# A change to a kernel

A Trainium2 kernel in Tile for eight cores. Each change is traced through the code before it is run; then its result is given, and at the end why.

## The inputs

From the reference program:

~~~python
kernel_name = 'mk_seq_preln_d1_jaxref_r8_87dfdf'
~~~

The reference program's inputs, by name, type and shape, before any split over the cores:

~~~text
L0_attn_x: bfloat16 [4, 1024, 128]
L0_attn_ln_gamma: bfloat16 [128]
L0_attn_ln_beta: bfloat16 [128]
L0_attn_w_qkv: bfloat16 [128, 3072]
L0_attn_w_out: bfloat16 [1024, 128]
L0_attn_b_out: bfloat16 [128]
L0_ffn_w_gate: bfloat16 [352, 128]
L0_ffn_w_up: bfloat16 [352, 128]
L0_ffn_w_down: bfloat16 [128, 352]
~~~

## The kernel

This version passes the check below.

~~~python
import numpy as np
import concourse.bass as bass
import concourse.tile as tile
from concourse import mybir
from concourse.masks import make_identity
F32 = mybir.dt.float32
BF = mybir.dt.bfloat16
I32 = mybir.dt.int32
F16 = mybir.dt.float16
R = mybir.dt.float32r
SHIFT = 4.0
RL_MIN = 1e-5
RL_MAX = 20.0
ALU = mybir.AluOpType
ACT = mybir.ActivationFunctionType
AX = mybir.AxisListType
EPS = 1e-5
MAGIC = 1.5 * 2.0**22
BIAS = 1.0 - 2.0**-22
def input_shard_spec():
    return {}
def _rope_table():
    inv_freq = 1.0 / 10000.0 ** (np.arange(0, 64, 2, dtype=np.float64) / 64)
    tab = np.zeros((2, 128, 2, 512), np.float32)
    for half in range(2):
        pos = np.zeros(512)
        for j in range(4):
            pos[j * 128 : (j + 1) * 128] = half * 512 + 4 * np.arange(128) + j
        for part in range(128):
            ang = pos * inv_freq[part % 32]
            tab[half, part, 0] = np.cos(ang)
            tab[half, part, 1] = np.sin(ang) * (-1.0 if (part // 32) % 2 == 0 else 1.0)
    return tab.astype(np.float16)
def _rsqrt(nc, pool, var, n, tag):
    y = pool.tile([128, n], F32, name=f"rs_y_{tag}")
    a = pool.tile([128, n], F32, name=f"rs_a_{tag}")
    h = pool.tile([128, n], F32, name=f"rs_h_{tag}")
    nc.vector.tensor_scalar(y[:].bitcast(I32), var.bitcast(I32), -0.5, 1597463007.0, ALU.mult, ALU.add)
    nc.vector.tensor_scalar(h[:], var, -0.5, None, ALU.mult)
    yield "op"
    for _ in range(2):
        if n == 1:
            nc.vector.scalar_tensor_tensor(a[:], y[:], h[:], y[:], ALU.mult, ALU.mult)
        else:
            nc.vector.tensor_tensor(a[:], y[:], y[:], ALU.mult)
            yield "op"
            nc.vector.tensor_tensor(a[:], a[:], h[:], ALU.mult)
        yield "op"
        nc.vector.scalar_tensor_tensor(y[:], a[:], 1.5, y[:], ALU.add, ALU.mult)
        yield "op"
    return y
def _quant(nc, pool, src, dst, n, tag, eng=None, half=False, rest=("op",)):
    eng = eng or nc.vector
    c = 0.5 if half else 1.0
    nb = n // 16
    v3 = lambda ap: ap.rearrange("p (b k) -> p b k", k=16)
    am = pool.tile([128, nb], F32, name=f"q_am_{tag}")
    s = pool.tile([128, nb], F32, name=f"q_s_{tag}")
    sb = pool.tile([128, nb], F32, name=f"q_sb_{tag}")
    inv = pool.tile([128, nb], F32, name=f"q_i_{tag}")
    v = pool.tile([128, n], F32, name=f"q_v_{tag}")
    m = pool.tile([128, n], F32, name=f"q_m_{tag}")
    nc.vector.tensor_reduce(am[:], v3(src), AX.X, ALU.max, apply_absolute_value=True)
    yield "op"
    nc.vector.tensor_scalar(sb[:], am[:], 1.0 / (6.0 * BIAS), 1e-12 / (c * BIAS), ALU.mult, ALU.max)
    nc.gpsimd.tensor_scalar(s[:], am[:], c / 6.0, 1e-12, ALU.mult, ALU.max)
    yield "op"
    nc.vector.reciprocal(inv[:], sb[:])
    yield "op"
    bc = lambda t: t[:].unsqueeze(2).to_broadcast([128, nb, 16])
    eng.tensor_tensor(v3(v[:]), v3(src), bc(inv), ALU.mult)
    yield from rest
    nc.vector.tensor_scalar(m[:].bitcast(I32), v[:].bitcast(I32), 0x7F800000, None, ALU.bitwise_and)
    yield "op"
    nc.vector.tensor_scalar(m[:], m[:], 1.0, MAGIC, ALU.max, ALU.mult)
    yield "op"
    eng.tensor_tensor(v[:], v[:], m[:], ALU.add)
    yield from rest
    eng.tensor_tensor(v[:], v[:], m[:], ALU.subtract)
    yield from rest
    eng.tensor_tensor(v3(dst), v3(v[:]), bc(s), ALU.mult)
    yield from rest
def kernel(tc, ins, outs):
    nc = tc.nc
    x = ins["L0_attn_x"]
    wqkv = ins["L0_attn_w_qkv"]
    wout = ins["L0_attn_w_out"]
    out = outs[0]
    tab_d = nc.inline_tensor(_rope_table(), name="rope_tab")
    from contextlib import ExitStack
    with ExitStack() as es:
        cst = es.enter_context(tc.sbuf_pool(name="cst", bufs=1))
        wk = es.enter_context(tc.sbuf_pool(name="wk", bufs=2))
        ptp = es.enter_context(tc.sbuf_pool(name="ptp", bufs=6))
        fk = es.enter_context(tc.sbuf_pool(name="fk", bufs=3))
        psS = es.enter_context(tc.psum_pool(name="psS", bufs=2))
        psO = es.enter_context(tc.psum_pool(name="psO", bufs=1))
        psM = es.enter_context(tc.psum_pool(name="psM", bufs=2))
        nc.scalar.preload_act_table(ACT.Exp)
        pid = nc.sync.partition_id()
        hh = nc.sync.snap(pid % 2)
        bat = nc.sync.snap(pid // 2)
        oh = 1 - hh
        xr = x[:, :, :].rearrange("b (h p j) d -> b h p (j d)", h=2, p=128, j=4)
        xin = [cst.tile([128, 512], BF, name=f"xin{b}") for b in range(2)]
        tab = [cst.tile([128, 2, 512], F16, name=f"tab{b}") for b in range(2)]
        wsb = cst.tile([128, 3, 512], BF, name="wsb")
        wo = cst.tile([128, 4, 128], BF, name="wo")
        gam = cst.tile([128, 1], BF, name="gam")
        bet = cst.tile([128, 1], BF, name="bet")
        bo = cst.tile([1, 128], BF, name="bo")
        fw = cst.tile([128, 1120], BF, name="fw")
        nc.sync.dma_start(
            out=xin[0][:], in_=xr[bass.ds(bat, 1), bass.ds(oh, 1)].rearrange("o q p f -> p (o q f)")
        )
        wv4 = wqkv[:, :].rearrange("k (t h c) -> k t h c", t=3, h=2)
        nc.sync.dma_start(
            out=wsb[:], in_=wv4[:, :, bass.ds(hh, 1), :].rearrange("k t o c -> k t (o c)")
        )
        nc.sync.dma_start(out=tab[0][:], in_=tab_d[bass.ds(oh, 1)].rearrange("o p t f -> p (o t) f"))
        nc.sync.dma_start(
            out=xin[1][:], in_=xr[bass.ds(bat, 1), bass.ds(hh, 1)].rearrange("o q p f -> p (o q f)")
        )
        nc.sync.dma_start(out=tab[1][:], in_=tab_d[bass.ds(hh, 1)].rearrange("o p t f -> p (o t) f"))
        nc.sync.dma_start(
            out=wo[:],
            in_=wout[:, :].rearrange("(h c p) n -> p h c n", h=2, p=128)[:, bass.ds(hh, 1)].rearrange(
                "p o c n -> p (o c) n"
            ),
        )
        nc.scalar.dma_start(out=gam[:], in_=ins["L0_attn_ln_gamma"][:].unsqueeze(1))
        nc.scalar.dma_start(out=bet[:], in_=ins["L0_attn_ln_beta"][:].unsqueeze(1))
        ident = cst.tile([128, 128], F32, name="ident")
        make_identity(nc, ident[:])
        shift = cst.tile([128, 1], F32, name="shift")
        nc.gpsimd.memset(shift[:], -SHIFT)
        vaug = cst.tile([128, 8, 8, 65], F16, name="vaug")
        nc.gpsimd.memset(vaug[:, :, :, 64:65], 1.0)
        nc.gpsimd.memset(fw[96:128, :], 0.0)
        ones1 = cst.tile([1, 128], BF, name="ones1")
        nc.gpsimd.memset(ones1[:], 1.0)
        nc.sync.dma_start(out=bo[:], in_=ins["L0_attn_b_out"][:].unsqueeze(0))
        for i, nm in enumerate(("L0_ffn_w_gate", "L0_ffn_w_up")):
            w = ins[nm]
            base = i * 384
            nc.sync.dma_start(
                out=fw[:, base : base + 256].rearrange("p (c k) -> p c k", c=2),
                in_=w[0:256, :].rearrange("(c p) k -> p c k", p=128),
            )
            nc.sync.dma_start(out=fw[0:96, base + 256 : base + 384], in_=w[256:352, :])
        nc.sync.dma_start(out=fw[:, 768:1120], in_=ins["L0_ffn_w_down"][:, :])
        wr = cst.tile([128, 5, 512], R, name="wr")
        wor = cst.tile([128, 4, 128], R, name="wor")
        gamf = cst.tile([128, 2], F32, name="gamf")
        xnT = [cst.tile([128, 512], R, name=f"xnT{b}") for b in range(2)]
        def run(g):
            while True:
                try:
                    next(g)
                except StopIteration as e:
                    return e.value
        def ln_block(b):
            st = wk.tile([128, 4, 6], F32, name="ln_st")
            mv = wk.tile([128, 4, 2], F32, name="ln_mv")
            vv = wk.tile([128, 4], F32, name="ln_vv")
            for j in range(4):
                nc.vector.bn_stats(st[:, j], xin[b][:, j * 128 : (j + 1) * 128])
                yield "op"
            for j in range(4):
                nc.vector.bn_aggr(mv[:, j], st[:, j])
                yield "op"
            nc.vector.tensor_scalar(vv[:], mv[:, :, 1], 1.0 + EPS, EPS * EPS, ALU.mult, ALU.add)
            yield "op"
            rs = yield from _rsqrt(nc, wk, vv[:], 4, "ln")
            xh = wk.tile([128, 512], F32, name="xh")
            for j in range(4):
                nc.vector.tensor_scalar(
                    xh[:, j * 128 : (j + 1) * 128],
                    xin[b][:, j * 128 : (j + 1) * 128],
                    mv[:, j, 0:1],
                    rs[:, j : j + 1],
                    ALU.subtract,
                    ALU.mult,
                )
                yield "op"
            tp = psM.tile([128, 512], F32, name="m")
            for j in range(4):
                nc.tensor.transpose(tp[:, j * 128 : (j + 1) * 128], xh[:, j * 128 : (j + 1) * 128], ident[:])
            nc.vector.tensor_scalar(xnT[b][:], tp[:], gamf[:, 0:1], gamf[:, 1:2], ALU.mult, ALU.add)
        qT = [[cst.tile([128, 512], F16, name=f"qT{p}{b}") for b in range(2)] for p in range(4)]
        kT = [[cst.tile([128, 512], F16, name=f"kT{p}{b}") for b in range(2)] for p in range(4)]
        def rope(t, p, b, eng):
            dst = (qT if t == 0 else kT)[p][b]
            pa = psM.tile([128, 512], F32, name="m")
            nc.tensor.matmul(pa[:], wr[:, t, p * 128 : (p + 1) * 128], xnT[b][:], start=True, stop=True)
            pb = psM.tile([128, 512], F32, name="m")
            nc.tensor.matmul(pb[:], wr[:, 3 + t, p * 128 : (p + 1) * 128], xnT[b][:], start=True, stop=True)
            m1 = wk.tile([128, 512], F16, name="rp1")
            m2 = wk.tile([128, 512], F16, name="rp2")
            nc.vector.tensor_tensor(m1[:], pa[:], tab[b][:, 0], ALU.mult)
            yield "step"
            nc.vector.tensor_tensor(m2[:], pb[:], tab[b][:, 1], ALU.mult)
            eng.tensor_tensor(dst[:], m1[:], m2[:], ALU.add)
            yield "step"
        def vproj(kt, on_act=False):
            b, j = divmod(kt, 4)
            pv = psM.tile([128, 512], F32, name="m")
            nc.tensor.matmul(pv[:], xnT[b][:, j * 128 : (j + 1) * 128], wr[:, 2], start=True, stop=True)
            src = pv[:].rearrange("p (h d) -> p h d", d=64)
            if on_act:
                nc.scalar.copy(vaug[:, kt, :, 0:64], src)
            else:
                nc.vector.tensor_copy(vaug[:, kt, :, 0:64], src)
        rl_all = cst.tile([128, 64], F32, name="rl_all")
        ve_all = cst.tile([128, 4], F32, name="ve_all")
        rl_n = [0]
        send0 = cst.tile([128, 512], F32, name="send0")
        every0 = cst.tile([128, 8, 512], F32, name="every0")
        part = cst.tile([128, 512], F32, name="part")
        res = [cst.tile([128, 128], BF, name=f"res{q}") for q in range(4)]
        every = [cst.tile([128, 8, 128], BF, name=f"every{q+1}") for q in range(4)]
        wqT = cst.tile([128, 2, 352], R, name="wqT")
        wdT = cst.tile([128, 3, 128], R, name="wdT")
        xb = cst.tile([128, 512], F32, name="xb")
        on0 = cst.tile([128, 4, 4, 128], F32, name="on0")
        oT0 = cst.tile([128, 4, 4, 128], R, name="oT0")
        fq = cst.tile([128, 1120], F32, name="fq")
        def wconv(t):
            wsv = wsb[:, t].rearrange("p (h two f) -> p h two f", two=2, f=32)
            wrv = wr[:, 3 + t].rearrange("p (h two f) -> p h two f", two=2, f=32)
            nc.gpsimd.tensor_copy(wrv[:, :, 0], wsv[:, :, 1])
            nc.gpsimd.tensor_copy(wrv[:, :, 1], wsv[:, :, 0])
        G, V = nc.gpsimd, nc.vector
        def wtrans(i):
            tp = psM.tile([128, 384], F32, name="m")
            for c in range(3):
                w = 128 if (c < 2 or i < 2) else 96
                nc.tensor.transpose(
                    tp[0:w, c * 128 : (c + 1) * 128],
                    fq[:, i * 384 + c * 128 : i * 384 + c * 128 + w],
                    ident[:],
                )
            if i < 2:
                nc.vector.tensor_copy(wqT[:, i], tp[:, 0:352])
            else:
                nc.vector.tensor_copy(wdT[:, 0:2].rearrange("p c f -> p (c f)"), tp[:, 0:256])
                nc.vector.tensor_copy(wdT[0:96, 2], tp[0:96, 256:384])
        def norm(o, dst):
            rl = rl_all[:, rl_n[0] : rl_n[0] + 4]
            rl_n[0] += 4
            nc.vector.reciprocal(rl, o[:, :, 64])
            nc.vector.tensor_tensor(dst, o[:, :, 0:64], rl.unsqueeze(2).to_broadcast([128, 4, 64]), ALU.mult)
        def otr0(p):
            tp = psM.tile([128, 512], F32, name="m")
            for qt in range(4):
                nc.tensor.transpose(tp[:, qt * 128 : (qt + 1) * 128], on0[:, p, qt], ident[:])
            nc.vector.tensor_copy(oT0[:, p].rearrange("p q f -> p (q f)"), tp[:])
        def oproj0():
            po = psM.tile([128, 512], F32, name="m")
            for qt in range(4):
                for p in range(4):
                    nc.tensor.matmul(
                        po[:, qt * 128 : (qt + 1) * 128], oT0[:, p, qt], wor[:, p], start=(p == 0), stop=(p == 3)
                    )
            nc.vector.tensor_copy(send0[:], po[:])
        def exchange0():
            inc = cc.remote_dma_broadcast_einops(
                every0[:], send0[:], remote_sem=cc.sems[0], repeat="R p f -> S p R f"
            )
            cc.wait_inc(cc.sems[0], inc, acquire=[every0[:]])
            nc.sync.dma_start(
                out=part[:],
                in_=every0[:]
                .rearrange("p (b h) f -> p b h f", h=2)[:, bass.ds(bat, 1), bass.ds(oh, 1), :]
                .rearrange("p o q f -> p (o q f)"),
            )
        def emit_S(st):
            s = psS.tile([128, 2, 512], F32, name="s")
            if st[0] == 0:
                _, p, kt = st
                for h in range(2):
                    hs = slice(h * 64, h * 64 + 64)
                    nc.tensor.matmul(
                        s[:, h],
                        kT[p][kt // 4][hs, (kt % 4) * 128 : (kt % 4 + 1) * 128],
                        qT[p][0][hs, :],
                        start=True,
                        stop=True,
                    )
            else:
                _, qt, p, k4 = st
                for kk in range(4):
                    for h in range(2):
                        hs = slice(h * 64, h * 64 + 64)
                        nc.tensor.matmul(
                            s[:, h, kk * 128 : (kk + 1) * 128],
                            kT[p][k4][hs, kk * 128 : (kk + 1) * 128],
                            qT[p][1][hs, qt * 128 : (qt + 1) * 128],
                            start=True,
                            stop=True,
                        )
            return s
        cur = {}
        def emit_PV(st, pt):
            if st[0] == 0:
                _, p, kt = st
                if kt == 0:
                    cur["oa"] = [psO.tile([128, 4, 65], F32, name=f"o{i}") for i in range(2)]
                oa = cur["oa"]
                for qt in range(4):
                    for h in range(2):
                        nc.tensor.matmul(
                            oa[qt // 2][:, (qt % 2) * 2 + h],
                            pt[:, h, qt * 128 : (qt + 1) * 128],
                            vaug[:, kt, 2 * p + h],
                            start=(kt == 0 and qt % 2 == 0 and h == 0),
                            stop=(kt == 7),
                            skip_group_check=True,
                        )
                if kt == 7:
                    for i in range(2):
                        norm(oa[i], on0[:, p, 2 * i : 2 * i + 2].rearrange("p q (h d) -> p (q h) d", d=64))
                    gens.append(block0_out(p))
            else:
                _, qt, p, k4 = st
                pp = p % 2
                if pp == 0 and k4 == 0:
                    cur["o"] = psO.tile([128, 4, 65], F32, name=f"o{p // 2}")
                if p == 0 and k4 == 0:
                    cur["on"] = wk.tile([128, 8, 64], F32, name="on")
                o, on = cur["o"], cur["on"]
                for kk in range(4):
                    for h in range(2):
                        nc.tensor.matmul(
                            o[:, pp * 2 + h],
                            pt[:, h, kk * 128 : (kk + 1) * 128],
                            vaug[:, k4 * 4 + kk, 2 * p + h],
                            start=(pp == 0 and k4 == 0 and kk == 0 and h == 0),
                            stop=(k4 == 1 and kk == 3),
                            skip_group_check=True,
                        )
                if pp == 1 and k4 == 1:
                    norm(o, on[:, (p // 2) * 4 : (p // 2) * 4 + 4])
                    if p == 3:
                        gens.append(ffn(qt, on))
        def block0_out(p):
            yield "step"
            otr0(p)
            yield "step"
            if p == 3:
                oproj0()
                yield "step"
                exchange0()
                nc.gpsimd.tensor_tensor(xb[:], xin[1][:], part[:], ALU.add)
        def ffn(qt, on):
            eng = V if qt == 3 else G
            yield "step"
            tp = psM.tile([128, 512], F32, name="m")
            for p in range(4):
                nc.tensor.transpose(
                    tp[:, p * 128 : (p + 1) * 128],
                    on[:, 2 * p : 2 * p + 2].rearrange("p h d -> p (h d)"),
                    ident[:],
                )
            oT = fk.tile([128, 512], R, name="oT")
            nc.vector.tensor_copy(oT[:], tp[:])
            yield "step"
            po = psM.tile([128, 128], F32, name="m")
            nc.tensor.matmul(po[:], ones1[:], bo[:], start=True, stop=False)
            for p in range(4):
                nc.tensor.matmul(po[:], oT[:, p * 128 : (p + 1) * 128], wor[:, p], start=False, stop=(p == 3))
            x2 = fk.tile([128, 128], F32, name="x2")
            nc.vector.tensor_tensor(x2[:], po[:], xb[:, qt * 128 : (qt + 1) * 128], ALU.add)
            yield "op"
            st = fk.tile([128, 6], F32, name="f_st")
            mv = fk.tile([128, 2], F32, name="f_mv")
            ve = ve_all[:, qt : qt + 1]
            nc.vector.bn_stats(st[:], x2[:])
            yield "op"
            nc.vector.bn_aggr(mv[:], st[:])
            yield "op"
            nc.vector.tensor_scalar(ve, mv[:, 1:2], EPS, None, ALU.add)
            yield "op"
            rs = yield from _rsqrt(nc, fk, ve, 1, "f")
            z = fk.tile([128, 128], F32, name="z")
            nc.vector.tensor_scalar(z[:], x2[:], mv[:, 0:1], rs[:], ALU.subtract, ALU.mult)
            yield "op"
            zq = fk.tile([128, 128], F32, name="zq")
            yield from _quant(nc, fk, z[:], zq[:], 128, "z")
            yield "step"
            tp = psM.tile([128, 128], F32, name="m")
            nc.tensor.transpose(tp[:], zq[:], ident[:])
            zT = fk.tile([128, 128], R, name="zT")
            nc.vector.tensor_copy(zT[:], tp[:])
            yield "step"
            g = psM.tile([128, 352], F32, name="m")
            nc.tensor.matmul(g[:], zT[:], wqT[:, 0], start=True, stop=True)
            y = psM.tile([128, 352], F32, name="m")
            nc.tensor.matmul(y[:], zT[:], wqT[:, 1], start=True, stop=True)
            if qt < 3:
                yield "step"
            th = fk.tile([128, 352], F32, name="th")
            nc.scalar.activation(th[:], g[:], ACT.Tanh, scale=0.5)
            yield "step"
            h1 = fk.tile([128, 352], F32, name="h1")
            nc.vector.scalar_tensor_tensor(h1[:], th[:], 1.0, g[:], ALU.add, ALU.mult)
            yield "op"
            nc.vector.tensor_tensor(h1[:], h1[:], y[:], ALU.mult)
            yield "op"
            hq = fk.tile([128, 352], F32, name="hq")
            yield from _quant(nc, fk, h1[:], hq[:], 352, "h", eng, half=True, rest=("op",) if qt == 3 else ("step", "step"))
            yield "step"
            tp = psM.tile([128, 384], F32, name="m")
            for c in range(3):
                w = 128 if c < 2 else 96
                nc.tensor.transpose(tp[0:w, c * 128 : (c + 1) * 128], hq[:, c * 128 : c * 128 + w], ident[:])
            hT = fk.tile([128, 3, 128], R, name="hT")
            nc.vector.tensor_copy(hT[:, 0:2].rearrange("p c f -> p (c f)"), tp[:, 0:256])
            nc.vector.tensor_copy(hT[0:96, 2], tp[0:96, 256:384])
            yield "step"
            pd = psM.tile([128, 128], F32, name="m")
            for c in range(3):
                w = 128 if c < 2 else 96
                nc.tensor.matmul(pd[:], hT[0:w, c], wdT[0:w, c], start=(c == 0), stop=(c == 2))
            nc.vector.tensor_tensor(res[qt][:], pd[:], x2[:], ALU.add)
            yield "step"
            inc = cc.remote_dma_broadcast_einops(
                every[qt][:], res[qt][:], remote_sem=cc.sems[1 + qt], repeat="R p f -> S p R f"
            )
            cc.wait_inc(cc.sems[1 + qt], inc, acquire=[every[qt][:]])
            ov = out[:, :, :].rearrange("b (h p j) d -> j p (b h) d", h=2, p=128, j=4)
            nc.sync.dma_start(out=ov[qt], in_=every[qt][:])
        def background():
            for v in (4, 6):
                vproj(v)
                vproj(v + 1)
                yield "step"
            for p in range(1, 4):
                yield from rope(1, p, 0, G)
                yield from rope(0, p, 0, G)
                yield from rope(1, p, 1, G)
                if p > 1:
                    yield from rope(0, p - 2, 1, G)
                if p == 2:
                    nc.gpsimd.tensor_copy(wor[:], wo[:])
            yield from rope(0, 2, 1, G)
            yield from rope(0, 3, 1, G)
        def wquant():
            for _ in range(8):
                yield "step"
            for _ in _quant(nc, cst, fw[:], fq[:], 1120, "w", G, rest=("step",) * 4):
                yield "step"
            for i in range(3):
                wtrans(i)
                yield "step"
        gens = []
        def advance(nops):
            live = list(gens)
            for _ in range(nops):
                for g in list(live):
                    try:
                        if next(g) == "step":
                            live.remove(g)
                    except StopIteration:
                        live.remove(g)
                        gens.remove(g)
        cc = es.enter_context(
            tc.collective(
                replica_groups=[list(range(8))], shared_outs=[every0[:]] + [e[:] for e in every], sems=5
            )
        )
        ET = mybir.EngineType
        es.enter_context(tc.manual_schedule(engines={ET.PE, ET.Activation, ET.DVE, ET.Pool}))
        wz = cst.tile([128, 512], BF, name="wz")
        nc.vector.memset(wz[:], 0.0)
        def warm(k, t):
            for i in range(k):
                nc.tensor.matmul(t, wz[:, 0:128], wz[:], start=True, stop=True)
        wt = psO.tile([128, 512], F32, name="o0")
        warm(14, wt[:])
        nc.scalar.copy(wr[:, 1], wsb[:, 1])
        nc.scalar.copy(wr[:, 0], wsb[:, 0])
        nc.scalar.copy(wr[:, 2], wsb[:, 2])
        wconv(1)
        wconv(0)
        nc.vector.tensor_copy(gamf[:, 0:1], gam[:])
        nc.vector.tensor_copy(gamf[:, 1:2], bet[:])
        l1 = ln_block(1)
        for k, _ in enumerate(ln_block(0)):
            if 8 <= k < 16 and k % 2:
                next(l1)
        warm(4, wt[:])
        rk, rq = rope(1, 0, 0, V), rope(0, 0, 0, V)
        next(rk)
        vs = [psS.tile([128, 2, 512], F32, name="s") for _ in range(2)]
        for kt in range(4):
            nc.tensor.matmul(
                vs[kt // 2][:, kt % 2], xnT[0][:, kt * 128 : (kt + 1) * 128], wr[:, 2], start=True, stop=True
            )
        for i in range(2):
            nc.scalar.copy(
                vaug[:, 2 * i : 2 * i + 2, :, 0:64], vs[i][:].rearrange("p k (h d) -> p k h d", d=64)
            )
        for _ in range(3):
            next(l1)
        next(rk)
        for _ in range(2):
            next(l1)
        next(rq)
        for _ in range(2):
            next(l1)
        next(rq)
        steps = [(0, p, kt) for p in range(4) for kt in range(8)]
        steps += [(1, qt, p, k4) for qt in range(4) for p in range(4) for k4 in range(2)]
        n = len(steps)
        S = {0: emit_S(steps[0]), 1: emit_S(steps[1])}
        run(l1)
        run(rope(1, 0, 1, V))
        gens.append(background())
        gens.append(wquant())
        P = {}
        for i in range(n):
            P[i] = ptp.tile([128, 2, 512], F16, name="pt")
            nc.scalar.activation(P[i][:], S.pop(i)[:], ACT.Exp, scale=0.125, bias=-SHIFT)
            if i:
                emit_PV(steps[i - 1], P.pop(i - 1))
            advance(5)
            if i + 2 < n:
                S[i + 2] = emit_S(steps[i + 2])
        emit_PV(steps[n - 1], P.pop(n - 1))
        while gens:
            advance(1000)
~~~

## The check

Each version is built for the chip and then run in the instruction-level simulator with its race detector on. The run must end, and the outputs must be finite and agree with the reference within bounds. A version can fail by a data race, a semaphore race, a deadlock, NaN or inf, wrong values, a read of memory that it has not written, or a refusal by the build. The simulator fills memory that was never written with NaN and refuses most reads of bytes that still belong to an earlier tile. Tile gives a tile its slot at its first write; tiles of one tag take their slots in the order in which the code first writes them, while other ready work may be reordered; a deadlock over slots is found when the kernel is built.

## Change 1, to the kernel above

~~~diff
--- before.py
+++ after.py
@@ -37,20 +37,23 @@
     h = pool.tile([128, n], F32, name=f"rs_h_{tag}")
     nc.vector.tensor_scalar(y[:].bitcast(I32), var.bitcast(I32), -0.5, 1597463007.0, ALU.mult, ALU.add)
     nc.vector.tensor_scalar(h[:], var, -0.5, None, ALU.mult)
-    yield "op"
+    yield "V", 0.14
     for _ in range(2):
         if n == 1:
             nc.vector.scalar_tensor_tensor(a[:], y[:], h[:], y[:], ALU.mult, ALU.mult)
         else:
             nc.vector.tensor_tensor(a[:], y[:], y[:], ALU.mult)
-            yield "op"
+            yield "V", 0.07
             nc.vector.tensor_tensor(a[:], a[:], h[:], ALU.mult)
-        yield "op"
+        yield "V", 0.13
         nc.vector.scalar_tensor_tensor(y[:], a[:], 1.5, y[:], ALU.add, ALU.mult)
-        yield "op"
+        yield "V", 0.07
     return y
-def _quant(nc, pool, src, dst, n, tag, eng=None, half=False, rest=("op",)):
-    eng = eng or nc.vector
+def _quant(nc, pool, src, dst, n, tag, pool_tt=False, half=False):
+    eng = nc.gpsimd if pool_tt else nc.vector
+    e = "G" if pool_tt else "V"
+    te = n * (0.0021 if pool_tt else 0.00104) + 0.07
+    t1 = n * 0.00104 + 0.07
     c = 0.5 if half else 1.0
     nb = n // 16
     v3 = lambda ap: ap.rearrange("p (b k) -> p b k", k=16)
@@ -61,25 +64,25 @@
     v = pool.tile([128, n], F32, name=f"q_v_{tag}")
     m = pool.tile([128, n], F32, name=f"q_m_{tag}")
     nc.vector.tensor_reduce(am[:], v3(src), AX.X, ALU.max, apply_absolute_value=True)
-    yield "op"
+    yield "V", t1
     nc.vector.tensor_scalar(sb[:], am[:], 1.0 / (6.0 * BIAS), 1e-12 / (c * BIAS), ALU.mult, ALU.max)
     nc.gpsimd.tensor_scalar(s[:], am[:], c / 6.0, 1e-12, ALU.mult, ALU.max)
-    yield "op"
+    yield "V", 0.08
     nc.vector.reciprocal(inv[:], sb[:])
-    yield "op"
+    yield "V", 0.07 + nb * 0.0065
     bc = lambda t: t[:].unsqueeze(2).to_broadcast([128, nb, 16])
     eng.tensor_tensor(v3(v[:]), v3(src), bc(inv), ALU.mult)
-    yield from rest
+    yield e, te
     nc.vector.tensor_scalar(m[:].bitcast(I32), v[:].bitcast(I32), 0x7F800000, None, ALU.bitwise_and)
-    yield "op"
+    yield "V", t1 / 2 + 0.03
     nc.vector.tensor_scalar(m[:], m[:], 1.0, MAGIC, ALU.max, ALU.mult)
-    yield "op"
+    yield "V", t1 / 2 + 0.03
     eng.tensor_tensor(v[:], v[:], m[:], ALU.add)
-    yield from rest
+    yield e, te
     eng.tensor_tensor(v[:], v[:], m[:], ALU.subtract)
-    yield from rest
+    yield e, te
     eng.tensor_tensor(v3(dst), v3(v[:]), bc(s), ALU.mult)
-    yield from rest
+    yield e, te
 def kernel(tc, ins, outs):
     nc = tc.nc
     x = ins["L0_attn_x"]
@@ -165,12 +168,12 @@
             vv = wk.tile([128, 4], F32, name="ln_vv")
             for j in range(4):
                 nc.vector.bn_stats(st[:, j], xin[b][:, j * 128 : (j + 1) * 128])
-                yield "op"
+                yield "V", 0.2
             for j in range(4):
                 nc.vector.bn_aggr(mv[:, j], st[:, j])
-                yield "op"
+                yield "V", 0.2
             nc.vector.tensor_scalar(vv[:], mv[:, :, 1], 1.0 + EPS, EPS * EPS, ALU.mult, ALU.add)
-            yield "op"
+            yield "V", 0.2
             rs = yield from _rsqrt(nc, wk, vv[:], 4, "ln")
             xh = wk.tile([128, 512], F32, name="xh")
             for j in range(4):
@@ -182,26 +185,35 @@
                     ALU.subtract,
                     ALU.mult,
                 )
-                yield "op"
+                yield "V", 0.2
             tp = psM.tile([128, 512], F32, name="m")
             for j in range(4):
                 nc.tensor.transpose(tp[:, j * 128 : (j + 1) * 128], xh[:, j * 128 : (j + 1) * 128], ident[:])
             nc.vector.tensor_scalar(xnT[b][:], tp[:], gamf[:, 0:1], gamf[:, 1:2], ALU.mult, ALU.add)
         qT = [[cst.tile([128, 512], F16, name=f"qT{p}{b}") for b in range(2)] for p in range(4)]
         kT = [[cst.tile([128, 512], F16, name=f"kT{p}{b}") for b in range(2)] for p in range(4)]
+        pm = [2]
+        def take(k):
+            while pm[0] < k:
+                yield "W", 0
+            pm[0] -= k
         def rope(t, p, b, eng):
             dst = (qT if t == 0 else kT)[p][b]
-            pa = psM.tile([128, 512], F32, name="m")
-            nc.tensor.matmul(pa[:], wr[:, t, p * 128 : (p + 1) * 128], xnT[b][:], start=True, stop=True)
-            pb = psM.tile([128, 512], F32, name="m")
-            nc.tensor.matmul(pb[:], wr[:, 3 + t, p * 128 : (p + 1) * 128], xnT[b][:], start=True, stop=True)
             m1 = wk.tile([128, 512], F16, name="rp1")
             m2 = wk.tile([128, 512], F16, name="rp2")
-            nc.vector.tensor_tensor(m1[:], pa[:], tab[b][:, 0], ALU.mult)
-            yield "step"
-            nc.vector.tensor_tensor(m2[:], pb[:], tab[b][:, 1], ALU.mult)
+            for i, m in enumerate((m1, m2)):
+                yield from take(1)
+                pa = psM.tile([128, 512], F32, name="m")
+                nc.tensor.matmul(
+                    pa[:], wr[:, 3 * i + t, p * 128 : (p + 1) * 128], xnT[b][:], start=True, stop=True
+                )
+                yield "P", 0.27
+                nc.vector.tensor_tensor(m[:], pa[:], tab[b][:, i], ALU.mult)
+                pm[0] += 1
+                if i == 0:
+                    yield "N", 0.6
             eng.tensor_tensor(dst[:], m1[:], m2[:], ALU.add)
-            yield "step"
+            yield "N", 0.94 if eng is nc.vector else 0.6
         def vproj(kt, on_act=False):
             b, j = divmod(kt, 4)
             pv = psM.tile([128, 512], F32, name="m")
@@ -232,6 +244,7 @@
             nc.gpsimd.tensor_copy(wrv[:, :, 1], wsv[:, :, 0])
         G, V = nc.gpsimd, nc.vector
         def wtrans(i):
+            yield from take(1)
             tp = psM.tile([128, 384], F32, name="m")
             for c in range(3):
                 w = 128 if (c < 2 or i < 2) else 96
@@ -240,29 +253,19 @@
                     fq[:, i * 384 + c * 128 : i * 384 + c * 128 + w],
                     ident[:],
                 )
+            yield "P", 0.5
             if i < 2:
                 nc.vector.tensor_copy(wqT[:, i], tp[:, 0:352])
             else:
                 nc.vector.tensor_copy(wdT[:, 0:2].rearrange("p c f -> p (c f)"), tp[:, 0:256])
                 nc.vector.tensor_copy(wdT[0:96, 2], tp[0:96, 256:384])
+            pm[0] += 1
+            yield "V", 0.5
         def norm(o, dst):
             rl = rl_all[:, rl_n[0] : rl_n[0] + 4]
             rl_n[0] += 4
             nc.vector.reciprocal(rl, o[:, :, 64])
             nc.vector.tensor_tensor(dst, o[:, :, 0:64], rl.unsqueeze(2).to_broadcast([128, 4, 64]), ALU.mult)
-        def otr0(p):
-            tp = psM.tile([128, 512], F32, name="m")
-            for qt in range(4):
-                nc.tensor.transpose(tp[:, qt * 128 : (qt + 1) * 128], on0[:, p, qt], ident[:])
-            nc.vector.tensor_copy(oT0[:, p].rearrange("p q f -> p (q f)"), tp[:])
-        def oproj0():
-            po = psM.tile([128, 512], F32, name="m")
-            for qt in range(4):
-                for p in range(4):
-                    nc.tensor.matmul(
-                        po[:, qt * 128 : (qt + 1) * 128], oT0[:, p, qt], wor[:, p], start=(p == 0), stop=(p == 3)
-                    )
-            nc.vector.tensor_copy(send0[:], po[:])
         def exchange0():
             inc = cc.remote_dma_broadcast_einops(
                 every0[:], send0[:], remote_sem=cc.sems[0], repeat="R p f -> S p R f"
@@ -327,7 +330,7 @@
                 if pp == 0 and k4 == 0:
                     cur["o"] = psO.tile([128, 4, 65], F32, name=f"o{p // 2}")
                 if p == 0 and k4 == 0:
-                    cur["on"] = wk.tile([128, 8, 64], F32, name="on")
+                    cur["on"] = fk.tile([128, 8, 64], F32, name="on")
                 o, on = cur["o"], cur["on"]
                 for kk in range(4):
                     for h in range(2):
@@ -344,17 +347,35 @@
                     if p == 3:
                         gens.append(ffn(qt, on))
         def block0_out(p):
-            yield "step"
-            otr0(p)
-            yield "step"
+            yield "V", 0.85
+            yield from take(1)
+            tp = psM.tile([128, 512], F32, name="m")
+            for qt in range(4):
+                nc.tensor.transpose(tp[:, qt * 128 : (qt + 1) * 128], on0[:, p, qt], ident[:])
+            yield "P", 0.6
+            nc.vector.tensor_copy(oT0[:, p].rearrange("p q f -> p (q f)"), tp[:])
+            pm[0] += 1
+            yield "V", 0.6
             if p == 3:
-                oproj0()
-                yield "step"
+                yield from take(1)
+                po = psM.tile([128, 512], F32, name="m")
+                for qt in range(4):
+                    for p in range(4):
+                        nc.tensor.matmul(
+                            po[:, qt * 128 : (qt + 1) * 128], oT0[:, p, qt], wor[:, p], start=(p == 0), stop=(p == 3)
+                        )
+                yield "P", 1.7
+                nc.vector.tensor_copy(send0[:], po[:])
+                pm[0] += 1
                 exchange0()
                 nc.gpsimd.tensor_tensor(xb[:], xin[1][:], part[:], ALU.add)
+                yield "V", 0.6
+                xb_time[0] = now[0] + 11.5
+        def until(t):
+            yield "U", t
         def ffn(qt, on):
-            eng = V if qt == 3 else G
-            yield "step"
+            yield "V", 0.42
+            yield from take(1)
             tp = psM.tile([128, 512], F32, name="m")
             for p in range(4):
                 nc.tensor.transpose(
@@ -362,108 +383,177 @@
                     on[:, 2 * p : 2 * p + 2].rearrange("p h d -> p (h d)"),
                     ident[:],
                 )
+            yield "P", 0.55
             oT = fk.tile([128, 512], R, name="oT")
             nc.vector.tensor_copy(oT[:], tp[:])
-            yield "step"
+            pm[0] += 1
+            yield "V", 0.6
+            while xb_time[0] is None:
+                yield "W", 0
+            yield "U", xb_time[0] - 0.7
+            yield from take(1)
             po = psM.tile([128, 128], F32, name="m")
             nc.tensor.matmul(po[:], ones1[:], bo[:], start=True, stop=False)
             for p in range(4):
                 nc.tensor.matmul(po[:], oT[:, p * 128 : (p + 1) * 128], wor[:, p], start=False, stop=(p == 3))
+            yield "P", 0.75
             x2 = fk.tile([128, 128], F32, name="x2")
             nc.vector.tensor_tensor(x2[:], po[:], xb[:, qt * 128 : (qt + 1) * 128], ALU.add)
-            yield "op"
+            pm[0] += 1
+            yield "V", 0.2
             st = fk.tile([128, 6], F32, name="f_st")
             mv = fk.tile([128, 2], F32, name="f_mv")
             ve = ve_all[:, qt : qt + 1]
             nc.vector.bn_stats(st[:], x2[:])
-            yield "op"
+            yield "V", 0.2
             nc.vector.bn_aggr(mv[:], st[:])
-            yield "op"
+            yield "V", 0.08
             nc.vector.tensor_scalar(ve, mv[:, 1:2], EPS, None, ALU.add)
-            yield "op"
+            yield "V", 0.07
             rs = yield from _rsqrt(nc, fk, ve, 1, "f")
             z = fk.tile([128, 128], F32, name="z")
             nc.vector.tensor_scalar(z[:], x2[:], mv[:, 0:1], rs[:], ALU.subtract, ALU.mult)
-            yield "op"
+            yield "V", 0.26
             zq = fk.tile([128, 128], F32, name="zq")
             yield from _quant(nc, fk, z[:], zq[:], 128, "z")
-            yield "step"
+            yield from take(1)
             tp = psM.tile([128, 128], F32, name="m")
             nc.tensor.transpose(tp[:], zq[:], ident[:])
+            yield "P", 0.2
             zT = fk.tile([128, 128], R, name="zT")
             nc.vector.tensor_copy(zT[:], tp[:])
-            yield "step"
+            pm[0] += 1
+            yield "V", 0.2
+            yield from take(2)
             g = psM.tile([128, 352], F32, name="m")
             nc.tensor.matmul(g[:], zT[:], wqT[:, 0], start=True, stop=True)
             y = psM.tile([128, 352], F32, name="m")
             nc.tensor.matmul(y[:], zT[:], wqT[:, 1], start=True, stop=True)
-            if qt < 3:
-                yield "step"
+            yield "P", 0.3
             th = fk.tile([128, 352], F32, name="th")
             nc.scalar.activation(th[:], g[:], ACT.Tanh, scale=0.5)
-            yield "step"
+            yield "N", 0.5 if now[0] > tail_time else 1.5
             h1 = fk.tile([128, 352], F32, name="h1")
             nc.vector.scalar_tensor_tensor(h1[:], th[:], 1.0, g[:], ALU.add, ALU.mult)
-            yield "op"
+            pm[0] += 1
+            yield "V", 0.43
             nc.vector.tensor_tensor(h1[:], h1[:], y[:], ALU.mult)
-            yield "op"
+            pm[0] += 1
+            yield "V", 0.43
             hq = fk.tile([128, 352], F32, name="hq")
-            yield from _quant(nc, fk, h1[:], hq[:], 352, "h", eng, half=True, rest=("op",) if qt == 3 else ("step", "step"))
-            yield "step"
+            yield from _quant(nc, fk, h1[:], hq[:], 352, "h", qt < 2, half=True)
+            yield from take(1)
             tp = psM.tile([128, 384], F32, name="m")
             for c in range(3):
                 w = 128 if c < 2 else 96
                 nc.tensor.transpose(tp[0:w, c * 128 : (c + 1) * 128], hq[:, c * 128 : c * 128 + w], ident[:])
+            yield "P", 0.55
             hT = fk.tile([128, 3, 128], R, name="hT")
             nc.vector.tensor_copy(hT[:, 0:2].rearrange("p c f -> p (c f)"), tp[:, 0:256])
             nc.vector.tensor_copy(hT[0:96, 2], tp[0:96, 256:384])
-            yield "step"
+            pm[0] += 1
+            yield "V", 0.53
+            yield from take(1)
             pd = psM.tile([128, 128], F32, name="m")
             for c in range(3):
                 w = 128 if c < 2 else 96
                 nc.tensor.matmul(pd[:], hT[0:w, c], wdT[0:w, c], start=(c == 0), stop=(c == 2))
+            yield "P", 0.5
             nc.vector.tensor_tensor(res[qt][:], pd[:], x2[:], ALU.add)
-            yield "step"
+            pm[0] += 1
             inc = cc.remote_dma_broadcast_einops(
                 every[qt][:], res[qt][:], remote_sem=cc.sems[1 + qt], repeat="R p f -> S p R f"
             )
+            yield "V", 0.2
+            yield "N", 2.0
             cc.wait_inc(cc.sems[1 + qt], inc, acquire=[every[qt][:]])
             ov = out[:, :, :].rearrange("b (h p j) d -> j p (b h) d", h=2, p=128, j=4)
             nc.sync.dma_start(out=ov[qt], in_=every[qt][:])
+        def vp(kt, on_act=False):
+            yield from take(1)
+            vproj(kt, on_act)
+            pm[0] += 1
+            yield ("N", 0.6) if on_act else ("V", 0.6)
+        def must(g):
+            for _ in g:
+                pass
         def background():
-            for v in (4, 6):
-                vproj(v)
-                vproj(v + 1)
-                yield "step"
+            must(l1)
+            must(rope(1, 0, 1, V))
+            yield from vp(4)
+            yield from vp(5, True)
+            yield from vp(6)
+            yield from vp(7, True)
             for p in range(1, 4):
                 yield from rope(1, p, 0, G)
-                yield from rope(0, p, 0, G)
+                yield from rope(0, p, 0, V if p == 1 else G)
+                done["q", p] = 1
+                yield "N", 0.3
                 yield from rope(1, p, 1, G)
+                done["k", p] = 1
                 if p > 1:
                     yield from rope(0, p - 2, 1, G)
                 if p == 2:
                     nc.gpsimd.tensor_copy(wor[:], wo[:])
             yield from rope(0, 2, 1, G)
             yield from rope(0, 3, 1, G)
+            done["b1"] = 1
         def wquant():
-            for _ in range(8):
-                yield "step"
-            for _ in _quant(nc, cst, fw[:], fq[:], 1120, "w", G, rest=("step",) * 4):
-                yield "step"
+            yield "U", 9.0
+            for e, d in _quant(nc, cst, fw[:], fq[:], 1120, "w", True):
+                yield e, d
+                yield "N", 1.0
             for i in range(3):
-                wtrans(i)
-                yield "step"
-        gens = []
-        def advance(nops):
-            live = list(gens)
-            for _ in range(nops):
-                for g in list(live):
-                    try:
-                        if next(g) == "step":
-                            live.remove(g)
-                    except StopIteration:
-                        live.remove(g)
-                        gens.remove(g)
+                yield from wtrans(i)
+        done = {}
+        xb_time = [None]
+        now = [0.0]
+        free = {"V": 0.0, "G": 0.0, "P": 0.0}
+        STEP = 0.96
+        tail_time = 64 * STEP
+        class Gens:
+            def __init__(self):
+                self.l = []
+            def append(self, g, ready=None):
+                self.l.append([now[0] if ready is None else ready, len(self.l), g])
+        gens = Gens()
+        def step_one(c):
+            t = max(c[0], 0.0)
+            now[0] = t
+            try:
+                e, d = next(c[2])
+            except StopIteration:
+                gens.l.remove(c)
+                return True
+            if e == "U":
+                c[0] = max(t, d)
+            elif e == "N":
+                c[0] = t + d
+            elif e == "W":
+                return False
+            else:
+                st = max(t, free[e]) if e != "P" else t
+                free[e] = st + d
+                c[0] = st + d + (0.13 if e == "V" else 0.2)
+            return True
+        def advance(T):
+            blocked = set()
+            while True:
+                cand = [c for c in gens.l if c[0] <= T and id(c) not in blocked]
+                if not cand:
+                    break
+                c = min(cand, key=lambda c: (c[0], -c[1]))
+                if step_one(c):
+                    blocked.clear()
+                else:
+                    blocked.add(id(c))
+            now[0] = T
+        def force(key):
+            while key not in done:
+                c = [c for c in gens.l if c[1] == 0][0]
+                if not step_one(c):
+                    o = min((x for x in gens.l if x is not c), key=lambda x: x[0])
+                    step_one(o)
         cc = es.enter_context(
             tc.collective(
                 replica_groups=[list(range(8))], shared_outs=[every0[:]] + [e[:] for e in every], sems=5
@@ -486,11 +576,15 @@
         nc.vector.tensor_copy(gamf[:, 0:1], gam[:])
         nc.vector.tensor_copy(gamf[:, 1:2], bet[:])
         l1 = ln_block(1)
+        run = must
         for k, _ in enumerate(ln_block(0)):
             if 8 <= k < 16 and k % 2:
                 next(l1)
-        warm(4, wt[:])
-        rk, rq = rope(1, 0, 0, V), rope(0, 0, 0, V)
+        warm(2, wt[:])
+        rk, rq = rope(1, 0, 0, G), rope(0, 0, 0, V)
+        for _ in range(8):
+            next(l1)
+        next(rk)
         next(rk)
         vs = [psS.tile([128, 2, 512], F32, name="s") for _ in range(2)]
         for kt in range(4):
@@ -501,32 +595,39 @@
             nc.scalar.copy(
                 vaug[:, 2 * i : 2 * i + 2, :, 0:64], vs[i][:].rearrange("p k (h d) -> p k h d", d=64)
             )
-        for _ in range(3):
+        next(l1)
+        next(rk)
+        next(rk)
+        next(l1)
+        next(rq)
+        next(rq)
+        next(l1)
+        must(rk)
+        must(rq)
+        for _ in range(5):
             next(l1)
-        next(rk)
-        for _ in range(2):
-            next(l1)
-        next(rq)
-        for _ in range(2):
-            next(l1)
-        next(rq)
         steps = [(0, p, kt) for p in range(4) for kt in range(8)]
         steps += [(1, qt, p, k4) for qt in range(4) for p in range(4) for k4 in range(2)]
         n = len(steps)
         S = {0: emit_S(steps[0]), 1: emit_S(steps[1])}
-        run(l1)
-        run(rope(1, 0, 1, V))
         gens.append(background())
         gens.append(wquant())
         P = {}
         for i in range(n):
             P[i] = ptp.tile([128, 2, 512], F16, name="pt")
             nc.scalar.activation(P[i][:], S.pop(i)[:], ACT.Exp, scale=0.125, bias=-SHIFT)
+            now[0] = i * STEP
             if i:
                 emit_PV(steps[i - 1], P.pop(i - 1))
-            advance(5)
+            advance(i * STEP + 0.5)
             if i + 2 < n:
-                S[i + 2] = emit_S(steps[i + 2])
+                st = steps[i + 2]
+                if st[0] == 0 and st[1]:
+                    force(("k", st[1]) if st[2] >= 4 else ("q", st[1]))
+                elif st[0] == 1:
+                    force("b1")
+                S[i + 2] = emit_S(st)
+        now[0] = n * STEP
         emit_PV(steps[n - 1], P.pop(n - 1))
-        while gens:
-            advance(1000)
+        advance(1e9)
+        assert not gens.l
~~~

### Trace

1. The hunks, in order.
 - `_rsqrt`, `_quant`, `ln_block`: yields become (engine, duration) pairs. `_quant` chooses Pool or DVE by `pool_tt`.
 - A counter `pm=[2]` and `take` guard the PSUM tag `m` of psM (2 slots).
 - `rope` holds one `m` tile at a time.
 - `wtrans`, `block0_out` and `ffn` take and return `pm`.
 - `on` moves from wk (2 slots) to fk (3 slots).
 - `ffn` waits for `xb_time`. Tag `x2` stays in fk.
 - `background` absorbs `must(l1)` and a rope, and sets `done` keys.
 - `advance(T)` becomes a virtual-time scheduler, with `force` beside it.
 - The prologue interleave and main loop are rewritten.

2. Does l1 survive the new interleave? `ln_block` yields 4+4+1+7+4 = 20 times. The loop over `ln_block(0)` advances l1 at k = 9, 11, 13, 15 (4 times), then 8, 1, 1, 1 and 5, which makes 20. Its transposes are left to `must(l1)` in `background`, where pm is 2. No StopIteration escapes.

3. Are Q, K and V emitted before S and PV use them? `must(rk)` and `must(rq)` precede `emit_S(steps[0])`. `force(("q", p))` covers K block 0 and Q block 0, and `("k", p)` covers K block 1. `force("b1")` runs at i=30. For p=0, kt=4, `must(rope(1, 0, 1, V))` runs in the first `advance`. The four `vp` tiles are emitted by about t=3, before the PV of step 4 at t=4.8. Every producer precedes its reader.

4. Can `force` spin on a "W"? Background needs one `m`. During its life the other holders are one `block0_out`, which holds at most one, and `wquant`, whose `wtrans` starts near t=32. So pm does not reach 0, and the loop ends.

5. Can two `m` tiles be exceeded? Outside `ln_block`, which emits its `m` tile's transposes and their reader together while pm is 2, each first write follows `take`, and each `pm[0] += 1` follows the emission of the last reader. `take(2)` covers g and y, returned one each after the two `h1` instructions. A third tile is never first written before a releasing read has been emitted.

6. What else is bounded by slots but not counted? The fk tags have 3 slots and there are four `ffn` generators. Tag `x2` is written by `nc.vector.tensor_tensor(x2[:], po[:], ...)` and last read by `nc.vector.tensor_tensor(res[qt][:], pd[:], x2[:], ALU.add)`. Both are DVE instructions, and DVE is in `manual_schedule(engines={ET.PE, ET.Activation, ET.DVE, ET.Pool})`, so emission order is queue order. Question: is x2 of qt=3 emitted before `res[0]`? The scheduler's numbers decide.

7. `xb_time`. `block0_out(3)` is appended at i=32, t=30.72. V 0.85 gives 31.70, P 0.6 gives 32.50, V 0.6 gives 33.23, P 1.7 gives 35.13, V 0.6 gives 35.86. `wquant` has sleeps of 1.0 and reaches its first `wtrans` at about 32.26, so it hardly shifts this. `xb_time` = 35.86+11.5 = 47.36, and the "U" gate is 46.66.

8. `ffn(0)` is appended at i=40 (t=38.4), finishes its oT copy near 40.4 and sleeps to 46.66. `ffn(1)` arrives at i=48 (46.08), so both run together and share V.
 - ffn 0 emits x2 at 47.61; ffn 1 at 49.06.
 - Alternating on V, ffn 0 emits `z` at 50.39 and ends its z quantisation at about 53.69. Its zT copy is emitted at 54.09.
 - `ffn(2)` arrives at 53.76 and takes one `m` at 54.31. ffn 0's `take(2)` waits for that tile's return at 55.06, then resumes at its own time 54.64. Tanh is at 55.14, and 1.5 later the first `h1` at 56.64.
 - ffn 2's `take(1)` succeeds once that `h1` returns an `m`, and its x2 is emitted at virtual time 56.74.
 - At this point x2 of qt 0, 1 and 2 fill the three slots, and no `res` has been emitted.

9. ffn 0 continues with `pool_tt` true (`qt < 2`), te = 352*0.0021+0.07 = 0.81. The max-reduce is emitted at about 58.03, the reciprocal at 58.88, and the first Pool multiply at 59.22. After two V operations the Pool add is at 61.86 and the subtract at 62.87. The subtract queues behind ffn 1's Pool multiply, which occupies 62.83 to 63.64. The last Pool multiply is at about 64.65. Then come P 0.55, V 0.53 and P 0.5 with their gaps, so `res[0]` is emitted at about 67.8.

10. `ffn(3)` is appended after the loop at `now[0] = n * STEP` = 61.44. V 0.42 starts at about 61.73 and gives 62.28. The transposes (P 0.55) give 63.03, and the oT copy (V 0.6) gives 63.76. The xb gate is long past, and `take(1)` finds a free `m`, since ffn 0 to 2 are in quantisation. P 0.75 gives 64.71, where x2 of qt=3 is emitted. That is about 3 units before `res[0]`.

11. Could the estimate be off enough to reverse the order? ffn 0 still needs a Pool multiply, transposes, the hT copies, three matmuls and the add after 64.65. ffn 3 would need to be held for 3 units by V or pm. V operations around then are 0.1 to 0.6 each, and no `take(2)` holder stands in the window: ffn 1 returned both tiles at 59.60 and 60.16, and ffn 2 is still in z quantisation. Contention on Pool from ffn 1 only pushes `res[0]` later. The order holds.

12. Consequence. On DVE the write of the fourth x2 stands ahead of `res[0]`. It needs a slot, but x2 of qt 0, 1 and 2 are each released only by `res[0]`, `res[1]` and `res[2]`, all later on the same in-order queue. The Trainium skill on the big picture says each engine has its own instruction stream, and its PSUM page calls the VectorE queue strict FIFO. The write therefore waits for an instruction behind itself.

13. Remaining places. `on` of qt=3 is first written at about i=60, after ffn 0's transposes at 38.95, so its slot is free. `oT` of qt=3 needs oT of qt=0, whose matmuls were emitted at 46.66. The smaller statistics tiles turn over sooner than x2. `block0_out` reuses the name `p` only after its last test of it.

14. Weighing. Data order and the `m` accounting close. The x2 cycle is fixed by the emission order and does not depend on simulator timing. The expected result is a slot deadlock, found while the kernel is built. The residual doubt is the hand-run virtual clock, with a margin near 3 units.

Verdict before the run: it deadlocks (chance of passing: 10 in 100).

### Result

The version deadlocked.

~~~text
concourse.bass_interp.DeadlockException: Deadlock detected!
Tile x2_1824 (needed by I-1825, InstTensorTensor from kernel.py::401) is waiting for a slot of tag 'x2' (without tag= or offset=, a tile's tag is its name) of pool 'fk' (bufs=3); all of that tag's slots are held by x2_1376, x2_1413, x2_1655.
If the tiles on a line above must be live at the same time, raise bufs= for their tag or give some of them another tag.
Core 0, ins I-1826, InstTensorScalarPtr from kernel.py::78 deadlocked waiting for instruction I-1825, InstTensorTensor from kernel.py::401 to start in instruction I-1826
Core 0, ins I-1827, InstTensorTensor from kernel.py::80 deadlocked waiting for instruction I-1826, InstTensorScalarPtr from kernel.py::78 to start in instruction I-1827
Core 0, ins I-1830, InstBNStats from kernel.py::407 deadlocked waiting for instruction I-1825, InstTensorTensor from kernel.py::401 to complete in instruction I-1830
Core 0, ins I-1830, InstBNStats from kernel.py::407 deadlocked waiting for instruction I-1827, InstTensorTensor from kernel.py::80 to start in instruction I-1830
Core 0, ins I-1835, InstTensorTensor from kernel.py::80 deadlocked waiting for instruction I-1826, InstTensorScalarPtr from kernel.py::78 to complete in instruction I-1835
Core 0, ins I-1836, InstTensorTensor from kernel.py::82 deadlocked waiting for instruction I-1827, InstTensorTensor from kernel.py::80 to complete in instruction I-1836
Core 0, ins I-1836, InstTensorTensor from kernel.py::82 deadlocked waiting for instruction I-1830, InstBNStats from kernel.py::407 to start in instruction I-1836
Core 0, ins I-1837, InstBNStatsAggregate from kernel.py::409 deadlocked waiting for instruction I-1830, InstBNStats from kernel.py::407 to complete in instruction I-1837
Core 0, ins I-1837, InstBNStatsAggregate from kernel.py::409 deadlocked waiting for instruction I-1836, InstTensorTensor from kernel.py::82 to start in instruction I-1837
Core 0, ins I-1839, InstTensorCopy from kernels/tile_own_79e30
~~~

## Trying a fix

Step 12 found it: x2_1824 is the x2 of qt=3, its write I-1825 is the fourth of tag 'x2', and x2_1376, x2_1413 and x2_1655 are those of qt 0, 1 and 2. With the emission order kept, a repair needs four x2 slots, one per ffn generator.

~~~diff
--- before.py
+++ after.py
@@ -398,5 +398,5 @@
                 nc.tensor.matmul(po[:], oT[:, p * 128 : (p + 1) * 128], wor[:, p], start=False, stop=(p == 3))
             yield "P", 0.75
-            x2 = fk.tile([128, 128], F32, name="x2")
+            x2 = cst.tile([128, 128], F32, name=f"x2_{qt}")
             nc.vector.tensor_tensor(x2[:], po[:], xb[:, qt * 128 : (qt + 1) * 128], ALU.add)
             pm[0] += 1
~~~

Four tags in the one-slot pool cst give every x2 its own slot, so no x2 write waits for a res add. Three 512-byte slots become four, 512 bytes more per partition, against a total near 193 KB. The virtual clock and emission order stay. The other fk tags of qt=0 are released before qt=3 first writes them, by the trace's times. The remaining doubt is a fault in the late tail or the collective that the deadlock hid. Chance of passing: 86 in 100.

The patched version passed the check.

The run confirms that four `x2` slots let the build order all instructions and that the outputs and the race detector pass; the patched version was not run on a chip. The patch cures the fault for the check. It adds no ordering, keeps the whole change and gives up 512 bytes per partition. Raising the bufs of tag `x2` alone would supply the same fourth slot, but that was not run.

## Why change 1 failed

The deciding rule: a rotating tag's new write must not stand, on an in-order queue, ahead of the last read that frees its slot. The slot count was 3 before the change too. There `ffn(0)`, advanced from i=40, emits `res[0]` on its twenty-first advance, at i=60, while `ffn(3)` is appended only after the loop. That fixed pace protected the tag; the `xb_time` gate removed it.

On a chip. The build stops while the instructions are being ordered, so no program exists and nothing reaches a chip.

The trace in hindsight. Steps 6 to 8, 10 and 12 carry the verdict and hold, as does the order that step 9 leads to. `ln_block` yields 20 and is advanced 4 + 16 times; `xb_time` is 47.36 and the gate 46.66. One detail of step 9 does not recount: with ffn 0's Pool add at 61.78, its subtract comes at 62.79, just ahead of ffn 1's Pool multiply at 62.83 and not behind it. The last Pool multiply is then emitted at 63.80 and starts at 64.41, after ffn 1's, and `res[0]` comes at 67.53, still 2.8 units after the fourth `x2` at about 64.7. Step 4 says too much with "pm does not reach 0": while `background` holds one `m` tile and a `block0_out` the other, `pm` is 0. What its argument needs is that `pm` is at least 1 when `background` asks for a tile, and that holds, since the others then hold at most one. The first result settles step 11's doubt: contention did not reverse the order. The patched version leaves the virtual clock alone and passes, so no second fault was hidden behind this one in the check.

To carry over. When a change re-times interleaved generators on an in-order queue, check for each rotating tag whether a new generator's first write can be emitted before the last read of the tile whose slot it reuses. A shared gate that bunches up early generators is the place to count live tiles against bufs.
